# A change to a kernel

A Trainium2 kernel in Tile. Each change is traced through the code before it is run; then its result is given, and at the end why.

## The inputs

The reference program's inputs, by name, type and shape:

~~~text
x: float32 [8, 2048, 64]
adj: int32 [2048, 2048]
L0_gnn_W: float32 [64, 64]
L0_gnn_a: float32 [128, 1]
L0_gnn_node_weights: float32 [2048]
L0_gnn_node_bias: float32 [2048]
L0_gnn_ln_gamma: float32 [64]
L0_gnn_ln_beta: float32 [64]
L1_gnn_w0: float32 [1, 1]
L1_gnn_b0: float32 [1]
L1_gnn_wa: float32 [64]
L1_gnn_ba: float32 [64]
L2_gnn_W_self: float32 [64, 64]
L2_gnn_b_self: float32 [64]
L2_gnn_W_neigh: float32 [64, 64]
L2_gnn_b_neigh: float32 [64]
L2_gnn_ln_gamma: float32 [64]
L2_gnn_ln_beta: float32 [64]
L3_gnn_Wh: float32 [4, 64, 64]
L3_gnn_bh: float32 [4, 64]
L3_gnn_Wo: float32 [64, 256]
L3_gnn_bo: float32 [64]
L3_gnn_gamma: float32 [64]
L3_gnn_beta: float32 [64]
~~~

## The kernel

This version passes the check below. Parts that the changes do not touch are left out, as marked.

~~~python
from contextlib import ExitStack
import concourse.bass as bass
import concourse.tile as tile
from concourse import mybir
from concourse.masks import make_identity
from concourse._compat import with_exitstack
F32 = mybir.dt.float32
BF16 = mybir.dt.bfloat16
F16 = mybir.dt.float16
FP8 = mybir.dt.float8e4
I32 = mybir.dt.int32
U32 = mybir.dt.uint32
# ... lines 13 to 15 left out
PSUM = bass.MemoryType.PSUM
P = 128
# ... lines 18 to 24 left out
def kernel_body(ctx: ExitStack, tc: tile.TileContext, ins: dict, out: bass.AP):
    nc = tc.nc
    x, adj = ins["x"], ins["adj"]
    B, N, D = x.shape
    NT = N // P
    BD = B * D
    NP = B // 2
    CW = 512
    NCH = N // CW
    TPC = CW // P
    HN = ins["L3_gnn_Wh"].shape[0]
    GN = 64
    GB = 32
    NG = P // GN
    GS = 5
    GE = GS * P
    SL = 24
    WINDOWS = [(0, 20), (10, 32), (20, 44), (32, 54), (44, 64)]
    def blocks_of(s):
        a, b = WINDOWS[s]
        return [(k, max(a, k * GB), min(b, (k + 1) * GB)) for k in range(GN // GB) if a < (k + 1) * GB and b > k * GB]
    FIRST_OF = [min(s for s in range(GS) if any(x[0] == k for x in blocks_of(s))) for k in range(GN // GB)]
    LAST_OF = [max(s for s in range(GS) if any(x[0] == k for x in blocks_of(s))) for k in range(GN // GB)]
    TOGETHER = ((0, 3), (1, 4), (2,))
    QS = [(s, x[0]) for s in range(GS) for x in blocks_of(s)]
    NQ = len(QS)
    MID = GS // 2
    FROM = [QS.index((s, WINDOWS[s][0] // GB)) * GB + WINDOWS[s][0] % GB for s in range(GS)]
    def node_block(g, k):
        return slice(g * GN + k * GB, g * GN + (k + 1) * GB)
    const = ctx.enter_context(tc.tile_pool(name="const", bufs=1))
# ... lines 56 to 59 left out
    ones_col = const.tile([P, 1], F32, name="ones_col")
    nc.vector.memset(ones_col, 1.0)
    flag = const.tile([1, 1], I32, name="flag")
    def rows(name, src, pool):
        n = src.shape[0]
        t = pool.tile([P, n], F32, name=name)
        nc.sync.dma_start(t, src.unsqueeze(0).to_broadcast([P, n]))
        return t
    def over(v, shape):
        for _ in shape[1:-1]:
            v = v.unsqueeze(1)
        return v.to_broadcast(shape)
    def along(v):
        return v.unsqueeze(len(v.shape)).to_broadcast([*v.shape, D])
# ... lines 74 to 79 left out
    def transposed(dst, src, psp):
        pt = psp.tile([P, NP, P], F32, name="pt")
        for p in range(NP):
            nc.tensor.transpose(pt[:, p], src[:, 2 * p:2 * p + 2, :].rearrange("p b d -> p (b d)"), ident)
        nc.scalar.copy(dst, pt)
    fast = ExitStack()
    main = fast.enter_context(tc.tile_pool(name="main", bufs=1))
    small = fast.enter_context(tc.tile_pool(name="small", bufs=2))
    dram = fast.enter_context(tc.tile_pool(name="tables", bufs=1, space=bass.MemoryType.DRAM))
# ... lines 89 to 95 left out
        for _ in range(3):
# ... lines 97 to 99 left out
    def norm_stats(chunks):
        n = len(chunks)
        st = small.tile([P, n, NP, 6], F32, name=f"st{n}")
        for c, v in enumerate(chunks):
            for a in range(NP):
                nc.vector.bn_stats(st[:, c, a], v[:, 2 * a:2 * a + 2, :].rearrange("p b d -> p d b"))
        triples = st.rearrange("p n a (k m) -> p (n a k) m", m=3)
        var, rstd, tmp, nmr = (small.tile([P, n * B], F32, name=f"ln_{k}{n}") for k in "vrtm")
        nc.vector.scalar_tensor_tensor(var, triples[:, :, 2], 1.0 / D, eps.to_broadcast(var.shape),
                                       op0=ALU.mult, op1=ALU.add)
        inv_sqrt(rstd, var, tmp)
        nc.vector.scalar_tensor_tensor(nmr, triples[:, :, 1], -1.0, rstd, op0=ALU.mult, op1=ALU.mult)
        return rstd, nmr
    def normed(chunks, stats):
        rstd, nmr = stats
        for c, v in enumerate(chunks):
            for b in range(B):
                k = c * B + b
                nc.scalar.activation(v[:, b], v[:, b], AF.Identity, scale=rstd[:, k:k + 1], bias=nmr[:, k:k + 1])
# ... lines 119 to 124 left out
    X = main.tile([P, NT, B, D], F32, name="X")
# ... lines 126 to 132 left out
    Sel = main.tile([P, NT, NG, NQ, GB], FP8, name="Sel")
# ... lines 134 to 139 left out
    DENSE = 7
    ET = fast.enter_context(tc.tile_pool(name="matrix", bufs=1)).tile([P, NT, DENSE * P], FP8, name="ET")
    def gather(dst, table, it, s, g):
        nc.gpsimd.indirect_dma_start(
            out=dst, out_offset=None, in_=table[:, :],
            in_offset=bass.IndirectOffsetOnAxis(ap=src[:, it, s, g:g + 1], axis=0))
    E = D + 1
# ... lines 147 to 153 left out
    rtab = dram.tile([N + 1, 2 * BD], F32, name="rtab")
    no_row(htab0)
    no_row(rtab)
    l0 = ExitStack()
    wp = l0.enter_context(tc.tile_pool(name="l0w", bufs=1))
# ... lines 159 to 163 left out
    ap_ = adj_.enter_context(tc.tile_pool(name="adjp", bufs=2))
    aps = adj_.enter_context(tc.tile_pool(name="adjps", bufs=2, space=PSUM))
    def load(it):
        at = ap_.tile([P, N], I32, name="at", bufs=3)
# ... lines 168 to 205 left out
    HALF = 2
    def node_products(t0, wk, ps):
        var, rstd, tmp = (wk.tile([P, HALF, B], F32, name=f"h_{k}") for k in "vrt")
        pq = wk.tile([P, HALF, NP, 2, 2], F32, name="pq")
        held = []
# ... lines 211 to 249 left out
    before = aw.tile([P, P], F32, name="before")
    nc.gpsimd.iota(before, pattern=[[1, P]], base=0, channel_multiplier=-1, allow_small_or_imprecise_dtypes=True)
# ... lines 252 to 273 left out
    for it in range(NT):
        at = ats.pop(it) if it in ats else load(it)
        nc.scalar.dma_start(X[:, it], x[:, it * P:(it + 1) * P, :].rearrange("b p d -> p b d"))
        on = ap_.tile([P, N], BF16, name="on")
        nc.scalar.activation(on, at, AF.Sign, bias=minus_half, accum_out=deg[:, it:it + 1])
        key = ap_.tile([P, N], F16, name="key")
# ... lines 280 to 312 left out
        nc.scalar.activation(apart, node_half, AF.Abs, scale=2.0, bias=ends[:, it:it + 1])
        nc.vector.tensor_scalar(SelT[:, it], apart, deg[:, it:it + 1], None, op0=ALU.is_lt, saturate=False)
        pl = plist[:, 1:1 + GS * NG * (SL + 1)].rearrange("p (g l) -> p g l", l=SL + 1)
        ps = plist[:, CW // 2:CW // 2 + GE].rearrange("p (s n) -> p s n", n=P)
# ... lines 317 to 320 left out
        for k in range(GN // GB):
            of = [q for q, x in enumerate(QS) if x[1] == k]
            nc.scalar.activation(Sel[:, it, :, of[0]:of[-1] + 1].rearrange("p g q n -> p q g n"),
                                 ps.rearrange("p s (g k n) -> p s g k n", k=GN // GB, n=GB)[:, FIRST_OF[k]:LAST_OF[k] + 1, :, k],
                                 AF.Copy, saturate=False)
        at_ = ap_.tile([P, GS, NG], F32, name="at_")
        nc.vector.tensor_tensor(at_, place.unsqueeze(2).to_broadcast(at_.shape),
                                pl[:, :, SL].rearrange("p (s g) -> p s g", g=NG), ALU.subtract)
        hit = ap_.tile([P, GS * NG, SL], F32, name="hit")
        nc.vector.tensor_tensor(hit, node_no[:, 0:SL].unsqueeze(1).to_broadcast(hit.shape),
                                at_.rearrange("p s g -> p (s g)").unsqueeze(2).to_broadcast(hit.shape), ALU.subtract)
        nc.vector.scalar_tensor_tensor(hit, hit, 1.0, pl[:, :, 0:SL], op0=ALU.is_equal, op1=ALU.mult)
        nc.vector.tensor_reduce(at_.rearrange("p s g -> p (s g)"), hit, AX.X, ALU.add)
        nc.vector.tensor_scalar(at_, at_, float(N), None, op0=ALU.min)
        nc.vector.tensor_scalar(src[:, it], at_, -1.0, float(N), op0=ALU.mult, op1=ALU.add)
        if it % HALF == HALF - 1:
# ... lines 337 to 344 stand in the diff
    HB = B // 2
    w0 = rows("w0", ins["L1_gnn_w0"].rearrange("a b -> (a b)"), wp)
    bb = rows("bb", ins["L1_gnn_b0"], wp)
    wa = rows("wa", ins["L1_gnn_wa"], wp)
    nc.vector.tensor_scalar_mul(w0, w0, 0.7071067811865476)
# ... lines 350 to 358 left out
    def fetch(it):
# ... lines 360 to 371 left out
        held[it] = hs, pe
    def weights(it):
        hs, pe = held[it]
        wm = wk.tile([P, NG, GS, B], F32, name="wm")
        for g in range(NG):
            nc.vector.tensor_tensor(wm[:, g], pe[:, 0, g], hs[g][:, :, :, 0], ALU.add)
        nc.vector.scalar_tensor_tensor(wm, wm, 0.2, wm, op0=ALU.mult, op1=ALU.max)
        nc.scalar.activation(pe[:, 1], wm, AF.Exp)
    def weigh(it):
        hs, pe = held[it]
        po = ps_o.tile([P, 2, CW], F32, name="po")
        pv = po[:, :, 0:HB * E].rearrange("p j (b e) -> p j b e", e=E)
        for g in range(NG):
            W = wk.tile([P, NQ, B, GB], F32, name="W", bufs=3)
            for k in range(GN // GB):
                of = [q for q, x in enumerate(QS) if x[1] == k]
                ss = [QS[q][0] for q in of]
                shape = [P, len(of), B, GB]
                nc.vector.tensor_tensor(W[:, of[0]:of[-1] + 1], Sel[:, it, g, of[0]:of[-1] + 1].unsqueeze(2).to_broadcast(shape),
                                        pe[:, 1, g, ss[0]:ss[-1] + 1].unsqueeze(3).to_broadcast(shape), ALU.mult)
            for n in range(NQ // 2):
                for t in range(B):
                    j, b = divmod(t, HB)
                    for q in (n, n + NQ // 2):
                        s, k = QS[q]
                        nc.tensor.matmul(pv[node_block(g, k), j, b], W[:, q, t], hs[g][:, s, t, 1:], start=(n == 0 and b == 0),
                                         stop=(n == NQ // 2 - 1 and b == HB - 1))
# ... lines 399 to 406 stand in the diff
    def combine(it):
        po = held.pop(it)
        z = ps_w.tile([P, B, D], F32, name="z")
        nc.vector.tensor_tensor(z.rearrange("p (j b) d -> p j b d", j=2), po[:, :, :, 1:],
                                H[:, it, :, 2:].rearrange("p (j b) d -> p j b d", j=2), ALU.add)
        nc.vector.tensor_tensor(z, z, over(g0, z.shape), ALU.mult)
        nc.vector.tensor_tensor(z, z, over(b0, z.shape), ALU.add)
        e = ps_w.tile([P, B, D], F32, name="e")
        nc.scalar.activation(e, z, AF.Exp)
        zs[it] = z, e
    def activate(it):
        z, e = zs.pop(it)
        nc.vector.scalar_tensor_tensor(X[:, it], e, 1.0, X[:, it], op0=ALU.min, op1=ALU.add)
        nc.vector.scalar_tensor_tensor(X[:, it], z, 0.0, X[:, it], op0=ALU.max, op1=ALU.add)
        if it % 2:
            stats[it - 1] = stats[it] = norm_stats([X[:, it - 1], X[:, it]])
    fs, rs = {}, {}
# ... lines 424 to 435 stand in the diff
        nc.vector.tensor_tensor(e, fs[it].rearrange("p (h b) d -> p h b d", h=2), over(wa, e.shape), ALU.mult)
        nc.scalar.activation(r[:, :, 0], r[:, :, 1], AF.Exp)
    def row_out(it):
        r = rs.pop(it)
        nc.vector.tensor_tensor(r[:, :, 1], fs.pop(it).rearrange("p (h b) d -> p h (b d)", h=2), r[:, :, 0], ALU.mult)
        nc.sync.dma_start(rtab[it * P:(it + 1) * P, :], r.rearrange("p h a n -> p (h a n)"))
# ... lines 442 to 576 stand in the diff
    RD = 2 * HN * NP
    recT = f3w.tile([RD, P], F32, name="recT")
    few = f3w.tile([RD, NT], F32, name="few")
    early = ExitStack()
# ... lines 581 to 588 left out
    mean_row = f3w.tile([P, P], F32, name="mean_row")
    nc.vector.memset(mean_row, 1.0 / (B * P))
    shift = f3w.tile([P, 1], F32, name="shift")
# ... lines 592 to 601 left out
        xTs[it] = hp.tile([P, NP * P], F32, name="xT", bufs=2)
# ... lines 603 to 637 left out
    def set_shifts():
        pm = misc([P, HN])
        nc.tensor.matmul(pm, mean_row, self_sc, start=True, stop=True)
        nc.vector.tensor_scalar(self_sc, pm, -1.0, LEVEL, op0=ALU.mult, op1=ALU.add)
        for h in range(HN):
# ... lines 643 to 695 stand in the diff
        sums, rss, selfs, shown = {}, {}, {}, []
        def newton(st):
            n = st.shape[1]
            triples = st.rearrange("p n a (k m) -> p (n a k) m", m=3)
            var, rstd, tmp, nmr = (small.tile([P, 4 * B], F32, name=f"l2_{k}", bufs=4)[:, 0:n * B] for k in "vrtm")
            nc.vector.scalar_tensor_tensor(var, triples[:, :, 2], 1.0 / D, eps.to_broadcast(var.shape), op0=ALU.mult, op1=ALU.add)
            inv_sqrt(rstd, var, tmp)
            nc.vector.scalar_tensor_tensor(nmr, triples[:, :, 1], -1.0, rstd, op0=ALU.mult, op1=ALU.mult)
            return rstd, nmr
        def take_stats(st, k, v):
            for a in range(NP):
                nc.vector.bn_stats(st[:, k, a], v[:, 2 * a:2 * a + 2, :].rearrange("p b d -> p d b"))
        def scaled(to, v, stats, k, b):
            rstd, nmr = stats
            own = slice(k * B + b, k * B + b + 1)
            nc.scalar.activation(to[:, b], v[:, b], AF.Identity, scale=rstd[:, own], bias=nmr[:, own])
        def both(v, stats, k, b, on_dve):
            rstd, nmr = stats
            for i, b_ in enumerate((b, b + 1, b + B // 2, b + B // 2 + 1)):
                own = slice(k * B + b_, k * B + b_ + 1)
                if i < 4 - on_dve:
                    scaled(v, v, stats, k, b_)
                else:
                    nc.vector.tensor_scalar(v[:, b_], v[:, b_], rstd[:, own], nmr[:, own], op0=ALU.mult, op1=ALU.add)
# ... lines 720 to 722 left out
        def chain(ts, st, left):
            stats = newton(st)
            for _ in range(WAIT if left else 0):
                yield False
# ... lines 727 to 740 stand in the diff
                engine = nc.gpsimd if by_pool else nc.vector
                engine.tensor_tensor(z, z, over(g2, [P, B, D]), ALU.mult)
                engine.tensor_tensor(X[:, t], z, X[:, t], ALU.add)
                if not by_pool:
                    take_stats(st, k, X[:, t])
            if left < 2:
                take_stats(st, 0, X[:, ts[0]])
            stats = newton(st)
            for _ in range(WAIT if left else 0):
                yield False
            for k, t in enumerate(ts):
                for b in range(0, B // 2, 2):
                    both(X[:, t], stats, k, b, 1 if left < 3 else 0)
# ... lines 754 to 757 left out
            show(ts[-1])
        def show(t):
            Xo = ones_x[len(shown) % len(ones_x)]
            shown.append(t)
            nc.gpsimd.tensor_copy(Xo[:, :, 1:], X[:, t, :, 1:])
            nc.sync.dma_start(xtab[t * P:(t + 1) * P, 0:BD // 2], Xo[:, 0:B // 2].rearrange("p b d -> p (b d)"))
            pair_of = xtab[t * P:(t + 1) * P, BD // 2:].rearrange("n (a k d) -> n a k d", k=2, d=D)
            for k_ in range(2):
                nc.sync.dma_start(pair_of[:, :, 1 - k_], Xo[:, B // 2 + k_::2])
        def advance():
            for c in list(chains):
                busy = next(c, None)
                if busy is None:
                    chains.remove(c)
# ... lines 772 to 784 stand in the diff
                together.pop()
                chains.append(chain(ts, st, len(sizes)))
        by_list = list(range(NT - 1, DENSE - 1, -1))
        quads = [(it, c) for it in by_list for c in range(len(TOGETHER))]
        def selection(n):
            if n < len(by_list):
                it = by_list[n]
                selfs[it] = wk.tile([P, NG, NQ, GB], F32, name="self_", bufs=3)
                nc.scalar.activation(selfs[it], Sel[:, it], AF.Copy)
        def fetch(n):
            if n < len(quads):
                it, c = quads[n]
                rss[n] = {}
                for s in TOGETHER[c]:
                    for g in range(NG):
                        rss[n][s, g] = gk.tile([P, BD], F32, name="rs")
                        gather(rss[n][s, g], ytab, it, s, g)
        def add_edges(n):
            it, c = quads[n]
            if c == 0:
                selection(by_list.index(it) + 2)
                sums[it] = pa.tile([P, BD], F32, name="pa")
            for (s, g), rs in rss[n].items():
                for k, _, _ in blocks_of(s):
                    nodes = node_block(g, k)
                    nc.tensor.matmul(sums[it][nodes], selfs[it][:, g, QS.index((s, k))], rs, start=(c == 0), stop=(c == len(TOGETHER) - 1))
            if c == len(TOGETHER) - 1:
                finish(it)
        beside = {**{2 + 4 * h: (prepare, h) for h in range(HN)}, 64: (turn_nodes, 0),
                  **{72 + 8 * h: (own_scores, h) for h in range(HN)}, 104: (set_shifts,)}
        steps = [(it, jt) for it in range(DENSE) for jt in range(NT)]
        LATE, EARLY = 18, 10
        engines = {mybir.EngineType.PE, mybir.EngineType.Activation, mybir.EngineType.DVE, mybir.EngineType.Pool}
        with tc.manual_schedule(engines=engines):
            fetch(0)
            fetch(1)
            selection(0)
            selection(1)
            n = 0
            for k, (it, jt) in enumerate(steps):
# ... lines 825 to 831 stand in the diff
                if k in beside:
                    f, *a = beside[k]
                    f(*a)
                for _ in range(2 if k % 2 == 0 else 1):
                    advance()
                while n < len(quads) and n * (len(steps) - LATE - EARLY) <= (k - LATE) * len(quads):
                    add_edges(n)
                    fetch(n + 2)
                    n += 1
            while chains:
                advance()
    ptab = dram.tile([N, 3 * BD], BF16, name="ptab")
# ... lines 844 to 850 left out
    with early, ExitStack() as heads:
        wk = heads.enter_context(tc.tile_pool(name="f3s", bufs=2))
        gk = heads.enter_context(tc.tile_pool(name="f3g", bufs=11))
        ps_t = heads.enter_context(tc.tile_pool(name="f3pst", bufs=1, space=PSUM))
        ps_s = heads.enter_context(tc.tile_pool(name="f3pss", bufs=2, space=PSUM))
        ps_o = heads.enter_context(tc.tile_pool(name="f3pso", bufs=2, space=PSUM))
# ... lines 857 to 862 left out
        def quarters(W, v, hs):
            pq = ps_s.tile([P, 2, 2, 2, P], F32, name="pscore")
            for n, h in enumerate(hs):
                for k in range(2):
                    own = slice(k * D, (k + 1) * D)
# ... lines 868 to 879 left out
        TURN = (0, 2, 1, 4, 3)
        steps = [(it, g, s) for it in range(NT) for g in range(NG) for s in TURN]
        OPEN, CLOSE = (0, 2), (1, 3)
        def fetch(k):
            it, g, s = steps[k]
            xss[k] = gk.tile([P, BD], F32, name="xs")
            gather(xss[k], xtab, it, s, g)
# ... lines 887 to 908 left out
        def back(k):
            it, g, s = steps[k]
            xs, w = xss.pop(k), ws.pop(k)
            for blk, a, b in blocks_of(s):
                if s == OPEN[blk]:
                    pos[it, g, blk] = ps_o.tile([P, NP, HN, GB], F32, name="po")
                po = pos[it, g, blk]
# ... lines 916 to 933 left out
        def invert(it):
# ... lines 935 to 940 left out
            R = Rs[it] = wk.tile([P, HN, 2, 2, P], F32, name="R", bufs=1)
# ... lines 942 to 946 left out
        def last_invert(it):
# ... lines 948 to 955 left out
            rec = last_recs.rearrange("p h (a k) -> p h a k", k=2)
# ... lines 957 to 965 left out
        def divide(it, h0):
            z = zs[it, h0].rearrange("p j h a n -> p j h (a n)")
            nc.vector.tensor_tensor(z, z, Rs[it][:, h0:h0 + 2].rearrange("p h j a n -> p j h (a n)"), ALU.mult)
        def wo_all(it):
            ph = ps_s.tile([P, 2, CW], F32, name="pscore")
            for h in range(HN):
                z = zs[it, h - h % 2]
                for k in range(2):
                    own = slice(k * D, (k + 1) * D)
# ... lines 975 to 997 left out
        def wo_products(it, h, pool=None):
# ... lines 999 to 1003 left out
        def add_head(it, h, ph):
# ... lines 1005 to 1010 left out
            else:
                so_far = h2s[it]
                h2 = h2s[it] = wk.tile([P, B, D], F32, name="h2")
                HB = B // 2
# ... lines 1015 to 1026 left out
        def pieces(it, eng=nc.gpsimd):
            h2f = h2s[it].rearrange("p b d -> p (b d)")
            hp3 = wk.tile([P, 3, BD], BF16, name="hp3")
            rest = wk.tile([P, BD], F32, name="rest", bufs=1)
            nc.scalar.copy(hp3[:, 0], h2f)
            nc.vector.tensor_tensor(rest, h2f, hp3[:, 0], ALU.subtract)
            nc.scalar.copy(hp3[:, 1], rest)
            eng.tensor_tensor(hp3[:, 2], rest, hp3[:, 1], ALU.subtract)
            nc.sync.dma_start(ptab[it * P:(it + 1) * P, :], hp3.rearrange("p k n -> p (k n)"))
            eng.tensor_tensor(X[:, it], X[:, it], over(b3, [P, B, D]), ALU.add)
# ... lines 1037 to 1039 left out
        def make_bar():
# ... lines 1041 to 1046 left out
            for g in range(NG):
                own = slice(g * GN, (g + 1) * GN)
                for k in range(GN // GB):
                    nc.vector.tensor_copy(bar[own, g, k], not_own[own, k * GB:(k + 1) * GB].unsqueeze(1).to_broadcast([GN, B, GB]))
        def node_side(it, pool, **kw):
            hi = pool.tile([P, 3, BD], BF16, name="hi")
# ... lines 1053 to 1067 left out
        engines = {mybir.EngineType.PE, mybir.EngineType.Activation, mybir.EngineType.DVE, mybir.EngineType.Pool}
        AHEAD = 7
        with tc.manual_schedule(engines=engines):
# ... lines 1071 to 1109 left out
    with ExitStack() as fifth:
        fp = fifth.enter_context(tc.tile_pool(name="f5w", bufs=1))
        gk = fifth.enter_context(tc.tile_pool(name="f5g", bufs=9))
# ... lines 1113 to 1115 left out
        ps_e = fifth.enter_context(tc.tile_pool(name="f5pse", bufs=1, space=PSUM))
        ps_o = fifth.enter_context(tc.tile_pool(name="f5pso", bufs=1, space=PSUM))
        g3 = rows("g3", ins["L3_gnn_gamma"], fp)
        for it in range(2):
# ... lines 1120 to 1125 left out
        hss, hsTs, pes, ws, wxs, zs, stats, sums = ({} for _ in range(8))
        def fetch(u):
            it, s = units[u]
            hs = hss[u] = gk.tile([P, NG, B, E], F32, name="hs")
            for g in range(NG):
                gather(hs[:, g].rearrange("p b e -> p (b e)"), ktab, it, s, g)
# ... lines 1132 to 1192 left out
                sums[it] = ps_o.tile([P, 2, CW], F32, name="po")
# ... lines 1194 to 1210 left out
        def divide(it):
            po = sums.pop(it)[:, :, 0:B // 2 * E].rearrange("p j (a e) -> p j a e", e=2 * E)
            rd = recs[:, it].rearrange("p (j a k) -> p j a k", j=2, a=2)
            for k in range(2):
                nc.vector.reciprocal(rd[:, :, :, k], po[:, :, :, k * (2 * E - 1)])
            z = zs[it] = fk.tile([P, B, D], F32, name="z", bufs=6)
            z4 = z.rearrange("p (j a k) d -> p j a k d", j=2, a=2)
            po = po[:, :, :, 1:1 + P].rearrange("p j a (k d) -> p j a k d", d=D)
            nc.vector.tensor_tensor(z4[:, 0], po[:, 0], along(rd[:, 0]), ALU.mult)
            for k in range(2):
                nc.vector.tensor_tensor(z4[:, 1, :, 1 - k], po[:, 1, :, k], along(rd[:, 1, :, k]), ALU.mult)
            leaky(it)
        def leaky(it):
            nc.vector.scalar_tensor_tensor(zs[it], zs[it], 0.2, zs[it], op0=ALU.mult, op1=ALU.max)
        PAIRED = NT - 2
        triples = {}
        def take_stats(it):
            t0 = it - it % 2 if it < PAIRED else it
            if it == t0:
                triples[t0] = small.tile([P, 2 if it < PAIRED else 1, NP, 6], F32, name=f"st{2 if it < PAIRED else 1}")
            for a in range(NP):
                nc.vector.bn_stats(triples[t0][:, it - t0, a], zs[it][:, 2 * a:2 * a + 2, :].rearrange("p b d -> p d b"))
# ... lines 1233 to 1240 left out
        def normalise(it, b0=0, b1=B):
            t0 = it - it % 2 if it < PAIRED else it
            rstd, nmr = stats[t0]
            for b in range(b0, b1):
                c = (it - t0) * B + b
                v, r, n = zs[it][:, b], rstd[:, c:c + 1], nmr[:, c:c + 1]
                if b % 2 and it >= PAIRED:
                    nc.vector.tensor_scalar(v, v, r, n, op0=ALU.mult, op1=ALU.add)
                else:
                    nc.scalar.activation(v, v, AF.Identity, scale=r, bias=n)
# ... lines 1251 to 1289 left out
        FIRST, TURNED, SCORED = range(3)
# ... lines 1291 to 1317 left out
        with tc.manual_schedule(engines=engines):
# ... lines 1319 to 1343 left out
        nc.tensor.matmul(pb, ones_col, nbad, start=True, stop=True)
# ... lines 1345 to 1349 left out
    with tc.If(bad > 0), ExitStack() as anyway:
        main = anyway.enter_context(tc.tile_pool(name="gmain", bufs=1))
        small = anyway.enter_context(tc.tile_pool(name="gsmall", bufs=2))
# ... lines 1353 to 1360 left out
        X = main.tile([P, NT, B, D], F32, name="X")
# ... lines 1362 to 1367 left out
        r_deg = main.tile([P, NT], F32, name="r_deg")
# ... lines 1369 to 1371 left out
        with tc.tile_pool(name="adjp", bufs=3) as ap_, tc.tile_pool(name="adjps", bufs=4, space=PSUM) as aps:
            for it in range(NT):
                at = ap_.tile([P, N], I32, name="at")
# ... lines 1375 to 1388 left out
                own = ap_.tile([P, P], F32, name="own")
# ... lines 1390 to 1427 left out
            wk = l0.enter_context(tc.tile_pool(name="l0k", bufs=5))
# ... lines 1429 to 1514 left out
                        rec = wk.tile([D, CW], F32, name="rec", tag="t2")
# ... lines 1516 to 1538 left out
            wp = l1.enter_context(tc.tile_pool(name="l1w", bufs=1))
            wk = l1.enter_context(tc.tile_pool(name="l1k", bufs=2))
            ps = l1.enter_context(tc.tile_pool(name="l1ps", bufs=3, space=PSUM))
            pa = l1.enter_context(tc.tile_pool(name="l1pa", bufs=4, space=PSUM))
# ... lines 1543 to 1548 left out
            R = wp.tile([P, NT, 2, 2, HB * D], F32, name="R")
            pc = [pa.tile([1, HB * D], F32, name="pa") for _ in range(2)]
# ... lines 1551 to 1590 left out
                    po = pa.tile([P, 2, HB * D], F32, name="pa")
# ... lines 1592 to 1597 left out
                    rec = wk.tile([P, HB * D], F32, name="rec")
# ... lines 1599 to 1604 left out
            wp = l2.enter_context(tc.tile_pool(name="l2w", bufs=1))
            wk = l2.enter_context(tc.tile_pool(name="l2k", bufs=2))
            ps = l2.enter_context(tc.tile_pool(name="l2ps", bufs=2, space=PSUM))
            pa = l2.enter_context(tc.tile_pool(name="l2pa", bufs=4, space=PSUM))
            Wsn = wp.tile([P, 2, P], F32, name="Wsn")
# ... lines 1610 to 1617 left out
            S = wp.tile([P, NT, B, D], F32, name="S")
            Y = wp.tile([P, NT, BD], F32, name="Y")
            for t in range(NT):
                xT = wk.tile([P, NP, P], F32, name="xT")
                transposed(xT, X[:, t], ps)
                for g in range(NP // 2):
                    py = pa.tile([P, 2, 2, P], F32, name="pa")
# ... lines 1625 to 1634 left out
                po = pa.tile([P, BD], F32, name="pa")
# ... lines 1636 to 1687 left out
            bias = wp.tile([D, HN + 1], F32, name="bias")
# ... lines 1689 to 1706 left out
                    xT = wp.tile([P, N], F32, name="xT")
# ... lines 1708 to 1721 left out
                            nc.tensor.matmul(ph[:, q], state["xT"][k * D:(k + 1) * D, ts],
                                             WhT[k * D:(k + 1) * D, h * D:(h + 1) * D], start=True, stop=True)
# ... lines 1724 to 1742 left out
                        pa = ps_a.tile([P, CW], F32, name="pa")
# ... lines 1744 to 1760 left out
                    po = ps_o.tile([P, CW], F32, name="po")
# ... lines 1762 to 1768 left out
                    rec = wk.tile([D, CW], F32, name="rec", bufs=1)
# ... lines 1770 to 1823 left out
~~~

## The check

Each version is built for the chip and then run in the instruction-level simulator with its race detector on. The run must end, and the outputs must be finite and agree with the reference within bounds. A version can fail by a data race, a semaphore race, a deadlock, NaN or inf, wrong values, a read of memory that it has not written, or a refusal by the build. The simulator fills memory that was never written with NaN and refuses most reads of bytes that still belong to an earlier tile. Tile gives a tile its slot at its first write; tiles of one tag take their slots in the order in which the code first writes them, while other ready work may be reordered; a deadlock over slots is found when the kernel is built.

## Change 1, to the kernel above

~~~diff
--- before.py
+++ after.py
@@ -337,8 +337,9 @@
             node_products(it - HALF + 1, ap_, aps)
     adj_.close()
     rk = l0.enter_context(tc.tile_pool(name="l0r", bufs=4))
-    wk = l0.enter_context(tc.tile_pool(name="l0k", bufs=2))
-    ps_e = l0.enter_context(tc.tile_pool(name="l0pse", bufs=2, space=PSUM))
+    l0k = ExitStack()
+    wk = l0k.enter_context(tc.tile_pool(name="l0k", bufs=2))
+    ps_e = l0k.enter_context(tc.tile_pool(name="l0pse", bufs=2, space=PSUM, side="right"))
     ps_o = l0.enter_context(tc.tile_pool(name="l0pso", bufs=2, space=PSUM))
     ps_w = l0.enter_context(tc.tile_pool(name="l0psw", bufs=1, space=PSUM))
     held, zs, stats = {}, {}, {}
@@ -399,8 +400,11 @@
         held[it] = pv
     def divide(it):
         po = held[it]
-        rd = wk.tile([P, 2, HB], F32, name="rd")
+        rd = rk.tile([P, 2, HB], F32, name="rd", bufs=2)
         nc.vector.reciprocal(rd, po[:, :, :, 0])
+        if it == NT - 1:
+            nc.vector.tensor_tensor(po[:, :, :, 1:], po[:, :, :, 1:], along(rd), ALU.mult)
+            return
         for t in range(B):
             j, b = divmod(t, HB)
             nc.scalar.activation(po[:, j, b, 1:], po[:, j, b, 1:], AF.Copy, scale=rd[:, j, b:b + 1])
@@ -424,12 +428,20 @@
     def normalise(it):
         rstd, nmr = stats.pop(it)
         own = slice(it % 2 * B, it % 2 * B + B)
-        normed([X[:, it]], (rstd[:, own], nmr[:, own]))
+        if it < NT - 2:
+            normed([X[:, it]], (rstd[:, own], nmr[:, own]))
+        else:
+            for b in range(B):
+                v, c = X[:, it, b], it % 2 * B + b
+                if b % 2:
+                    nc.scalar.activation(v, v, AF.Identity, scale=rstd[:, c:c + 1], bias=nmr[:, c:c + 1])
+                else:
+                    nc.vector.tensor_scalar(v, v, rstd[:, c:c + 1], nmr[:, c:c + 1], op0=ALU.mult, op1=ALU.add)
         f = fs[it] = rk.tile([P, B, D], F32, name="f")
         nc.scalar.activation(f, X[:, it], AF.Exp, scale=w0, bias=bb)
-        if it % 2:
-            for t in (it - 1, it):
-                nc.scalar.activation(fs[t], fs[t], AF.Ln, bias=ones_col)
+    def soften(t0):
+        for t in (t0, t0 + 1):
+            nc.scalar.activation(fs[t], fs[t], AF.Ln, bias=ones_col)
     def logits(it):
         r = rs[it] = rk.tile([P, 2, 2, HB * D], F32, name="r")
         e = r[:, :, 1].rearrange("p h (b d) -> p h b d", d=D)
@@ -442,135 +454,252 @@
     engines = {mybir.EngineType.PE, mybir.EngineType.Activation, mybir.EngineType.DVE, mybir.EngineType.Pool}
     with tc.manual_schedule(engines=engines):
         fetch(0)
-        for k in range(NT + 5):
+        for k in range(NT):
             if k + 1 < NT:
                 fetch(k + 1)
-            if k < NT:
-                weights(k)
-            if 1 <= k <= NT:
+            weights(k)
+            if k == NT - 1:
+                weigh(k)
+            if k >= 1:
                 divide(k - 1)
-            if 2 <= k <= NT + 1:
+            if k >= 2:
                 combine(k - 2)
-            if k < NT:
+            if k < NT - 1:
                 weigh(k)
-            if 2 <= k <= NT + 1:
+            if k >= 2:
                 activate(k - 2)
-            if 3 <= k <= NT + 2:
+            if k >= 3:
                 normalise(k - 3)
+                if k % 2 == 0:
+                    soften(k - 4)
             if k % 2 and k >= 5:
                 logits(k - 5)
                 logits(k - 4)
             if k % 2 == 0 and k >= 6:
                 row_out(k - 6)
                 row_out(k - 5)
+    l0k.close()
+    r_stack, l1 = ExitStack(), ExitStack()
+    ra = r_stack.enter_context(tc.tile_pool(name="l1ra", bufs=1, side="right", reuse_waits="tile"))
+    slots = [l1.enter_context(tc.tile_pool(name="l1pa0", bufs=2, space=PSUM, side="right", reuse_waits="tile"))]
+    first_slot = slots[0]
+    R, rfs, sums = {}, {}, {}
+    SOON, FIRST = 5, 3
+    def rows_tile(jt, pool):
+        R[jt] = pool.tile([P, 3, 2, 2, HB * D], BF16, name=f"R{jt}")
+    def load_rows(jt):
+        if jt < NT:
+            rfs[jt] = ra.tile([P, 2 * BD], F32, name="rf", bufs=2)
+            nc.sync.dma_start(rfs[jt], rtab[jt * P:(jt + 1) * P, :])
+    def pieces(jt):
+        if jt < NT:
+            rf = rfs.pop(jt)
+            hi, mid, lo = (R[jt][:, q].rearrange("p h a n -> p (h a n)") for q in range(3))
+            if jt < SOON:
+                nc.gpsimd.tensor_copy(hi, rf)
+                nc.gpsimd.tensor_tensor(rf, rf, hi, ALU.subtract)
+                nc.gpsimd.tensor_copy(mid, rf)
+                nc.gpsimd.tensor_tensor(lo, rf, mid, ALU.subtract)
+                return
+            nc.scalar.copy(hi, rf)
+            nc.vector.tensor_tensor(rf, rf, hi, ALU.subtract)
+            nc.scalar.copy(mid, rf)
+            nc.vector.tensor_tensor(lo, rf, mid, ALU.subtract)
+    def new_sums():
+        pool = slots.pop(0)
+        return pool, [pool.tile([P, 2, HB * D], F32, name="pa") for _ in range(2)]
+    def add_rows(it, jt):
+        if jt == 0:
+            sums[it] = new_sums()
+        po = sums[it][1]
+        for q in range(3):
+            for h in range(2):
+                nc.tensor.matmul(po[h].rearrange("p a f -> p (a f)"), ET[:, jt, it * P:(it + 1) * P],
+                                 R[jt][:, q, h].rearrange("p a f -> p (a f)"),
+                                 start=(jt == 0 and q == 0), stop=(jt == NT - 1 and q == 2))
+    for jt in range(11):
+        rows_tile(jt, ra)
+    with tc.manual_schedule(engines=engines):
+        load_rows(0)
+        load_rows(1)
+        row_out(NT - 6)
+        row_out(NT - 5)
+        for t in range(SOON):
+            pieces(t)
+            load_rows(t + 2)
+            add_rows(0, t)
+        combine(NT - 2)
+        divide(NT - 1)
+        activate(NT - 2)
+        normalise(NT - 3)
+        soften(NT - 4)
+        combine(NT - 1)
+        activate(NT - 1)
+        logits(NT - 4)
+        logits(NT - 3)
+        normalise(NT - 2)
+        normalise(NT - 1)
+        row_out(NT - 4)
+        row_out(NT - 3)
+        soften(NT - 2)
+        for t in (NT - 2, NT - 1):
+            logits(t)
+        for t in (NT - 2, NT - 1):
+            row_out(t)
     l0.close()
-    with ExitStack() as l1:
-        wp = l1.enter_context(tc.tile_pool(name="l1w", bufs=1))
-        wk = l1.enter_context(tc.tile_pool(name="l1k", bufs=2))
-        gk = l1.enter_context(tc.tile_pool(name="l1g", bufs=6))
-        pa = l1.enter_context(tc.tile_pool(name="l1pa", bufs=8, space=PSUM))
-        R = {jt: wp.tile([P, 3, 2, 2, HB * D], BF16, name=f"R{jt}") for jt in reversed(range(NT))}
-        rfs = {}
-        def load_rows(jt):
-            if jt < NT:
-                rfs[jt] = wk.tile([P, 2 * BD], F32, name="rf")
-                nc.sync.dma_start(rfs[jt], rtab[jt * P:(jt + 1) * P, :])
-        def pieces(jt):
-            if jt < NT:
-                rf = rfs.pop(jt)
-                hi, mid, lo = (R[jt][:, q].rearrange("p h a n -> p (h a n)") for q in range(3))
-                nc.scalar.copy(hi, rf)
-                nc.vector.tensor_tensor(rf, rf, hi, ALU.subtract)
-                nc.scalar.copy(mid, rf)
-                nc.vector.tensor_tensor(lo, rf, mid, ALU.subtract)
-        def new_sums():
-            return [pa.tile([P, 2, HB * D], F32, name="pa") for _ in range(2)]
-        def add_rows(po, it, jt):
-            for q in range(3):
-                for h in range(2):
-                    nc.tensor.matmul(po[h].rearrange("p a f -> p (a f)"), ET[:, jt, it * P:(it + 1) * P],
-                                     R[jt][:, q, h].rearrange("p a f -> p (a f)"),
-                                     start=(jt == 0 and q == 0), stop=(jt == NT - 1 and q == 2))
-        done, later, stats = set(), {}, {}
-        def at_step(k, f, *a):
-            later.setdefault(k, []).append((f, a))
-        def finish(it, k):
-            po = sums.pop(it)
-            for h in range(2):
-                rec = wk.tile([P, HB * D], F32, name="rec")
-                nc.vector.reciprocal(rec, po[h][:, 0])
-                nc.vector.tensor_tensor(po[h][:, 1], po[h][:, 1], rec, ALU.mult)
-                Xs = X[:, it, h * HB:(h + 1) * HB, :].rearrange("p b d -> p (b d)")
-                nc.vector.tensor_tensor(Xs, po[h][:, 1], Xs, ALU.add)
-            done.add(it)
-            if it ^ 1 in done:
-                at_step(k + 2, take_stats, it & ~1)
-                at_step(k + 6, scale, it & ~1)
-        def take_stats(t0):
-            stats[t0] = norm_stats([X[:, t0], X[:, t0 + 1]])
-        def scale(t0):
-            normed([X[:, t0], X[:, t0 + 1]], stats.pop(t0))
-        FIRST = 3
-        sums = {}
-        quads = [(it, c) for it in range(NT - 1, DENSE - 1, -1) for c in range(len(TOGETHER))]
-        rss, selfs = {}, {}
-        def fetch(n):
-            if n < len(quads):
-                it, c = quads[n]
-                rss[n] = {}
-                for s in TOGETHER[c]:
-                    for g in range(NG):
-                        rss[n][s, g] = gk.tile([P, 2, BD], F32, name="rs")
-                        gather(rss[n][s, g].rearrange("p h n -> p (h n)"), rtab, it, s, g)
-        def add_edges(n):
-            it, c = quads[n]
-            if c == 0:
-                selfs[it] = wk.tile([P, NG, NQ, GB], F32, name="self_")
-                nc.scalar.activation(selfs[it], Sel[:, it], AF.Copy)
-                sums[it] = new_sums()
-            for h in range(2):
-                for (s, g), rs in rss[n].items():
-                    for k, _, _ in blocks_of(s):
-                        nodes = node_block(g, k)
-                        nc.tensor.matmul(sums[it][h][nodes].rearrange("p a f -> p (a f)"), selfs[it][:, g, QS.index((s, k))],
-                                         rs[:, h], start=(c == 0), stop=(c == len(TOGETHER) - 1))
-        steps = [(it, jt) for jt in range(NT) for it in range(FIRST)] + [(it, jt) for it in range(FIRST, DENSE) for jt in range(NT)]
-        LATE, EARLY = 9, 4
-        engines = {mybir.EngineType.PE, mybir.EngineType.Activation, mybir.EngineType.DVE, mybir.EngineType.Pool}
-        with tc.manual_schedule(engines=engines):
-            load_rows(0)
-            load_rows(1)
-            fetch(0)
-            fetch(1)
-            pieces(0)
-            load_rows(2)
-            pieces(1)
-            load_rows(3)
-            n = 0
-            for k, (it, jt) in enumerate(steps):
-                if k % FIRST == 0 and k < NT * FIRST:
-                    pieces(jt + 2)
-                    load_rows(jt + 4)
-                if jt == 0:
-                    sums[it] = new_sums()
-                add_rows(sums[it], it, jt)
-                if jt == NT - 1:
-                    finish(it, k)
-                while n < len(quads) and n * (len(steps) - LATE - EARLY) <= (k - LATE) * len(quads):
-                    add_edges(n)
-                    if quads[n][1] == len(TOGETHER) - 1:
-                        finish(quads[n][0], k)
-                    fetch(n + 2)
-                    n += 1
-                for f, a in later.pop(k, ()):
-                    f(*a)
-            for k in sorted(later):
-                for f, a in later[k]:
-                    f(*a)
+    rb = r_stack.enter_context(tc.tile_pool(name="l1rb", bufs=1, side="right", reuse_waits="tile"))
+    for jt in range(11, NT):
+        rows_tile(jt, rb)
+    gk = l1.enter_context(tc.tile_pool(name="l1g", bufs=6, reuse_waits="tile"))
+    wk = l1.enter_context(tc.tile_pool(name="l1k", bufs=2, reuse_waits="tile"))
+    slots.append(l1.enter_context(tc.tile_pool(name="l1pa1", bufs=2, space=PSUM, reuse_waits="tile")))
+    last_slots = list(slots[-1:])
+    more = ExitStack()
+    slots += [more.enter_context(tc.tile_pool(name=f"l1pa{k}", bufs=2, space=PSUM, reuse_waits="tile")) for k in (2, 3)]
+    done, later, stats, normal = set(), [], {}, []
+    rss, selfs = {}, {}
+    by_list = list(range(NT - 1, DENSE - 1, -1))
+    quads = [(it, c) for it in by_list for c in range(len(TOGETHER))]
+    def finish(it):
+        pool, po = sums.pop(it)
+        for h in range(2):
+            rec = wk.tile([P, HB * D], F32, name="rec")
+            nc.vector.reciprocal(rec, po[h][:, 0])
+            nc.vector.tensor_tensor(po[h][:, 1], po[h][:, 1], rec, ALU.mult)
+            Xs = X[:, it, h * HB:(h + 1) * HB, :].rearrange("p b d -> p (b d)")
+            nc.vector.tensor_tensor(Xs, po[h][:, 1], Xs, ALU.add)
+        slots.append(pool)
+        done.add(it)
+        if it ^ 1 in done:
+            later.extend([None, (take_stats, it & ~1), None, None, None, (scale, it & ~1)])
+    def take_stats(t0):
+        stats[t0] = norm_stats([X[:, t0], X[:, t0 + 1]])
+    def scale(t0):
+        normed([X[:, t0], X[:, t0 + 1]], stats.pop(t0))
+        normal.extend([t0, t0 + 1])
+    def due():
+        while later:
+            x = later.pop(0)
+            if x is None:
+                return
+            x[0](*x[1:])
+    def selection(n):
+        if n < len(by_list):
+            it = by_list[n]
+            selfs[it] = wk.tile([P, NG, NQ, GB], F32, name="self_", bufs=3)
+            nc.scalar.activation(selfs[it], Sel[:, it], AF.Copy)
+    ahead = [(n, s, g) for n, (it, c) in enumerate(quads) for s in TOGETHER[c] for g in range(NG)]
+    IN_FLIGHT = 6
+    def fetch(count):
+        for n, s, g in ahead[:count]:
+            rs = rss.setdefault(n, {})[s, g] = gk.tile([P, 2, BD], F32, name="rs")
+            gather(rs.rearrange("p h n -> p (h n)"), rtab, quads[n][0], s, g)
+        del ahead[:count]
+    def add_edges(n):
+        it, c = quads[n]
+        if c == 0:
+            selection(by_list.index(it) + 2)
+            sums[it] = new_sums()
+        for h in range(2):
+            for (s, g), rs in rss[n].items():
+                for k, _, _ in blocks_of(s):
+                    nodes = node_block(g, k)
+                    nc.tensor.matmul(sums[it][1][h][nodes].rearrange("p a f -> p (a f)"), selfs[it][:, g, QS.index((s, k))],
+                                     rs[:, h], start=(c == 0), stop=(c == len(TOGETHER) - 1))
+        if c == len(TOGETHER) - 1:
+            finish(it)
+        fetch(len(rss.pop(n)))
+    steps = [(it, jt) for jt in range(SOON) for it in range(1, FIRST)] + \
+            [(it, jt) for jt in range(SOON, NT) for it in range(FIRST)] + [(it, jt) for it in range(FIRST, DENSE) for jt in range(NT)]
+    AMID, LATE = 18, 14
+    n = 0
+    with tc.manual_schedule(engines=engines):
+        fetch(IN_FLIGHT)
+        pieces(SOON)
+        load_rows(SOON + 2)
+        selection(0)
+        selection(1)
+        made = SOON + 1
+        for k, (it, jt) in enumerate(steps):
+            if made < NT and (k % 3 == 2 or jt + 2 >= made):
+                pieces(made)
+                load_rows(made + 2)
+                made += 1
+            add_rows(it, jt)
+            if jt == NT - 1:
+                finish(it)
+            due()
+            if k >= LATE and n < AMID and (k - LATE) * AMID >= n * (len(steps) - LATE):
+                add_edges(n)
+                n += 1
+    more.close()
+    r_stack.close()
+    slots[:] = [first_slot, *last_slots]
+    l2y = ExitStack()
+    wp = l2y.enter_context(tc.tile_pool(name="l2w", bufs=1, side="right", reuse_waits="tile"))
+    turned = ExitStack()
+    tk = turned.enter_context(tc.tile_pool(name="l2t", bufs=2, side="right", reuse_waits="tile"))
+    ps = turned.enter_context(tc.tile_pool(name="l2ps", bufs=2, space=PSUM, reuse_waits="tile"))
+    pa = turned.enter_context(tc.tile_pool(name="l2py", bufs=1, space=PSUM, reuse_waits="tile"))
     xtab = dram.tile([N + 1, BD], F32, name="xtab")
     ytab = dram.tile([N + 1, BD], F32, name="ytab")
     no_row(xtab)
     no_row(ytab)
+    Wsn = wp.tile([P, 2, P], F32, name="Wsn")
+    nc.gpsimd.memset(Wsn, 0.0)
+    for k, w in enumerate(("L2_gnn_W_self", "L2_gnn_W_neigh")):
+        nc.sync.dma_start(Wsn[0:D, k, 0:D], ins[w])
+        nc.sync.dma_start(Wsn[D:P, k, D:P], ins[w])
+    bsn = rows("bs", ins["L2_gnn_b_self"], wp)
+    bn = rows("bn", ins["L2_gnn_b_neigh"], wp)
+    nc.vector.tensor_tensor(bsn, bsn, bn, ALU.add)
+    g2 = rows("g2", ins["L2_gnn_ln_gamma"], wp)
+    b2 = rows("b2", ins["L2_gnn_ln_beta"], wp)
+    S = [wp.tile([P, B, D], F32, name=f"S{t}") for t in range(NT)]
+    Y = [wp.tile([P, 3, NP, P], BF16, name=f"Y{t}") for t in range(NT)]
+    xts = {}
+    def turn_x(t):
+        xts[t] = tk.tile([P, NP, P], F32, name="xT")
+        transposed(xts[t], X[:, t], ps)
+    def products(t):
+        xT = xts.pop(t)
+        py = pa.tile([P, NP, 2, P], F32, name="py")
+        for p in range(NP):
+            nc.tensor.matmul(py[:, p].rearrange("p a n -> p (a n)"), xT[:, p],
+                             Wsn.rearrange("p a n -> p (a n)"), start=True, stop=True)
+        hi, mid, lo = (Y[t][:, k] for k in range(3))
+        y = tk.tile([P, NP, P], F32, name="y", bufs=3)
+        nc.scalar.copy(y, py[:, :, 1])
+        nc.sync.dma_start(ytab[t * P:(t + 1) * P, :], y.rearrange("p a n -> p (a n)"))
+        nc.gpsimd.tensor_copy(hi, y)
+        nc.vector.tensor_tensor(S[t].rearrange("p (q b) d -> p q b d", b=2), py[:, :, 0].rearrange("p q (b d) -> p q b d", d=D),
+                                over(bsn, [P, NP, 2, D]), ALU.add)
+        rest = tk.tile([P, NP, P], F32, name="rest", bufs=3)
+        nc.vector.tensor_tensor(rest, py[:, :, 1], hi, ALU.subtract)
+        nc.scalar.copy(mid, rest)
+        nc.gpsimd.tensor_tensor(lo, rest, mid, ALU.subtract)
+        nc.vector.tensor_tensor(X[:, t], X[:, t], over(b2, [P, B, D]), ALU.add)
+    with tc.manual_schedule(engines=engines):
+        shown, count = [], 0
+        while count < NT:
+            if n < len(quads):
+                add_edges(n)
+                n += 1
+            due()
+            due()
+            if n == len(quads) and not normal and len(shown) == count:
+                while later and not normal:
+                    due()
+            for _ in range(1 if n % 2 else 2):
+                if normal:
+                    t = normal.pop(0)
+                    turn_x(t)
+                    shown.append(t)
+                if count < len(shown) - 1 or (count < len(shown) and not normal):
+                    products(shown[count])
+                    count += 1
+    turned.close()
+    l1.close()
     f3w = fast.enter_context(tc.tile_pool(name="f3w", bufs=1))
     recs = f3w.tile([P, NT, B], F32, name="recs")
     last_recs = f3w.tile([P, HN, B], F32, name="last_recs")
@@ -643,53 +772,14 @@
             for k in range(2):
                 row = slice(k * D, k * D + 1)
                 nc.vector.tensor_copy(G[row, h, row], self_sc[row, h:h + 1])
-    with ExitStack() as l2:
-        wp = l2.enter_context(tc.tile_pool(name="l2w", bufs=1))
+    with l2y, ExitStack() as l2:
         wk = l2.enter_context(tc.tile_pool(name="l2k", bufs=2))
         ps_m = l2.enter_context(tc.tile_pool(name="l2pm", bufs=2, space=PSUM))
-        Wsn = wp.tile([P, 2, P], F32, name="Wsn")
-        nc.gpsimd.memset(Wsn, 0.0)
-        for k, w in enumerate(("L2_gnn_W_self", "L2_gnn_W_neigh")):
-            nc.sync.dma_start(Wsn[0:D, k, 0:D], ins[w])
-            nc.sync.dma_start(Wsn[D:P, k, D:P], ins[w])
-        bsn = rows("bs", ins["L2_gnn_b_self"], wp)
-        bn = rows("bn", ins["L2_gnn_b_neigh"], wp)
-        nc.vector.tensor_tensor(bsn, bsn, bn, ALU.add)
-        g2 = rows("g2", ins["L2_gnn_ln_gamma"], wp)
-        b2 = rows("b2", ins["L2_gnn_ln_beta"], wp)
         for h in range(HN):
             load_weights(h)
-        r_deg = wp.tile([P, NT], F32, name="r_deg")
+        r_deg = f3w.tile([P, NT], F32, name="r_deg")
         nc.vector.tensor_scalar(r_deg, deg, 1.0, None, op0=ALU.max)
         nc.vector.reciprocal(r_deg, r_deg)
-        S = wp.tile([P, NT, B, D], F32, name="S")
-        Y = wp.tile([P, NT, 3, NP, P], BF16, name="Y")
-        by_matrix, by_list = list(range(DENSE)), list(range(NT - 1, DENSE - 1, -1))
-        turns = by_matrix[:3] + [t for k in range(0, NT - DENSE, 2) for t in by_list[k:k + 2] + by_matrix[k + 3:k + 5]]
-        turns = sorted(range(NT), key=lambda t: turns.index(t) if t in turns else NT)
-        with ExitStack() as turned:
-            tk = turned.enter_context(tc.tile_pool(name="l2t", bufs=2))
-            ps = turned.enter_context(tc.tile_pool(name="l2ps", bufs=2, space=PSUM))
-            pa = turned.enter_context(tc.tile_pool(name="l2py", bufs=2, space=PSUM))
-            for t in turns:
-                xT = tk.tile([P, NP, P], F32, name="xT")
-                transposed(xT, X[:, t], ps)
-                py = pa.tile([P, NP, 2, P], F32, name="py")
-                for p in range(NP):
-                    nc.tensor.matmul(py[:, p].rearrange("p a n -> p (a n)"), xT[:, p],
-                                     Wsn.rearrange("p a n -> p (a n)"), start=True, stop=True)
-                hi, mid, lo = (Y[:, t, k] for k in range(3))
-                y = tk.tile([P, NP, P], F32, name="y", bufs=3)
-                nc.scalar.copy(y, py[:, :, 1])
-                nc.sync.dma_start(ytab[t * P:(t + 1) * P, :], y.rearrange("p a n -> p (a n)"))
-                nc.gpsimd.tensor_copy(hi, y)
-                nc.vector.tensor_tensor(S[:, t].rearrange("p (q b) d -> p q b d", b=2), py[:, :, 0].rearrange("p q (b d) -> p q b d", d=D),
-                                        over(bsn, [P, NP, 2, D]), ALU.add)
-                rest = tk.tile([P, NP, P], F32, name="rest", bufs=3)
-                nc.vector.tensor_tensor(rest, py[:, :, 1], hi, ALU.subtract)
-                nc.scalar.copy(mid, rest)
-                nc.gpsimd.tensor_tensor(lo, rest, mid, ALU.subtract)
-                nc.vector.tensor_tensor(X[:, t], X[:, t], over(b2, [P, B, D]), ALU.add)
         gk = l2.enter_context(tc.tile_pool(name="l2g", bufs=8))
         pa = l2.enter_context(tc.tile_pool(name="l2pa", bufs=4, space=PSUM))
         pz = l2.enter_context(tc.tile_pool(name="l2pz", bufs=2, space=PSUM))
@@ -727,14 +817,14 @@
             st = small.tile([P, 4, NP, 6], F32, name="l2_sx")[:, 0:len(ts)]
             for k, t in enumerate(ts):
                 if left < 2:
-                    z = S[:, t]
+                    z = S[t]
                     for b in range(0, B // 2, 2):
                         both(z, stats, k, b, 1)
                         yield True
                 else:
                     z = pz.tile([P, B, D], F32, name="z")
                     for b in range(B):
-                        scaled(z, S[:, t], stats, k, b)
+                        scaled(z, S[t], stats, k, b)
                         if b % 2:
                             yield True
                 by_pool = left < 2 and k == 0
@@ -772,13 +862,13 @@
                 elif busy:
                     return
         def finish(it):
-            sf = S[:, it].rearrange("p b d -> p (b d)")
+            sf = S[it].rearrange("p b d -> p (b d)")
             nc.vector.scalar_tensor_tensor(sf, sums.pop(it), r_deg[:, it:it + 1], sf, op0=ALU.mult, op1=ALU.add)
             nc.vector.tensor_scalar(sf, sf, 0.0, None, op0=ALU.max)
             if not together:
                 together.append((small.tile([P, 4, NP, 6], F32, name="l2_st")[:, 0:sizes[0]], []))
             st, ts = together[0]
-            take_stats(st, len(ts), S[:, it])
+            take_stats(st, len(ts), S[it])
             ts.append(it)
             if len(ts) == sizes[0]:
                 sizes.pop(0)
@@ -825,7 +915,7 @@
                 if jt == 0:
                     sums[it] = pa.tile([P, BD], F32, name="pa")
                 for q in range(3):
-                    nc.tensor.matmul(sums[it], ET[:, jt, it * P:(it + 1) * P], Y[:, jt, q].rearrange("p a n -> p (a n)"),
+                    nc.tensor.matmul(sums[it], ET[:, jt, it * P:(it + 1) * P], Y[jt][:, q].rearrange("p a n -> p (a n)"),
                                      start=(jt == 0 and q == 0), stop=(jt == NT - 1 and q == 2))
                 if jt == NT - 1:
                     finish(it)
~~~

### Trace

1. Inventory, in diff order.
   - Hunk 1: `wk` and `ps_e` move to a stack `l0k`; `ps_e` goes to the right side.
   - Hunk 2: `rd` moves to `rk` with `bufs=2`; the last `divide` is one VectorE multiply in PSUM.
   - Hunk 3: `normalise` splits its last two tiles between ScalarE and VectorE; `Ln` moves to `soften`.
   - Hunk 4: the layer-0 loop ends at `NT`, and its tail overlaps the first `add_rows(0, t)`. R tiles go to `ra`/`rb`, and sums go to four two-bank pools in `slots`. Gathers go through `ahead`, and the layer-2 products overlap the last nine edge units.
   - Hunks 5 to 8: `S` and `Y` become lists, `r_deg` goes to `f3w`, and `l2y` holds `wp`.

2. Sizes. `po` as `[P, BD]` in one bank and NP tiles of 128 give BD=512, B=8, D=64, HB=4. `range(11, NT)` and the sizes fit NT=16, which is taken here. NQ: windows give 1+1+2+1+1=6.

3. Is every layer-0 stage run once, in order?
   - The loop k=0..15 covers divide 0..14, combine and activate 0..13, and normalise 0..12.
   - `soften(k-4)` runs at k=4..14, giving pairs 0..10. `normalise(1)` comes just before `soften(0)` at k=4.
   - Logits at k=5..15 cover 0..11; row_out at k=6..14 covers 0..9.
   - The tail does row_out 10, 11; combine 14; divide 15; activate 14; normalise 13; soften 12; combine 15; activate 15; logits 12, 13; normalise 14, 15; row_out 12, 13; soften 14; logits and row_out 14, 15.
   - Nothing is missed. `divide(14)` at k=15 precedes `combine(14)`.

4. At k=15 `weigh(15)` comes before `combine(13)`, yet `po` has two buffers. Does that lock?
   - po(15) takes the slot of po(13), whose last reader is `combine(13)`, later in the code.
   - TensorE waits there. VectorE goes on: W numbers 30 and 31 take slots of 27 and 28, whose matmuls belong to tiles 13 and 14 and stand ahead of tile 15 on TensorE. Then come the reciprocal of 14 and `combine(13)`.
   - `combine(13)` needs the scaling of 13 (k=14) and `z`, freed by `activate(12)` at k=14. None of these needs a matmul of 15.
   - The slot is given at the first write, a matmul of 15, and none of these needs it, so the wait has no cycle.

5. Ring depth in `rk`. f(12) takes f(8)'s slot, released by `row_out(8)` at k=14. f(14) and f(15) need row_out 10 and 11, first in the tail. r(14) needs `row_out(10)` too. Two `rd` buffers suffice, since each is consumed inside its `divide`.

6. Operands. `tensor_tensor(po[..1:], po[..1:], along(rd))` has one PSUM input and one SBUF input and an F32 output; the Trainium skill's PSUM page allows at most one tensor input from PSUM. In `normalise` the column c is `it % 2 * B + b`, the same scalar as `rstd[:, own]` gave. The Pool split in `pieces` touches only SBUF (`rf`, `hi`, `mid`, `lo`), each lane on its own partitions.

7. PSUM banks. Layer 0: `pe` is 640 B, 2 banks; `po` 2×2; `z` and `e` 1 each; total 8. Closing `l0k` frees the right two, which `l1pa0` takes. Later 4 pools × 2 = 8. After `more.close()`: 4, plus `pt` 2×1, plus `py` 4096 B = 2, total 8. All fit exactly.

8. Could `more.close()` drop sums still open?
   - Steps number 10+33+64=107. Unit n runs when (k-14)*18 >= n*93.
   - Unit 0 at k=14, 2 at 25, 5 at 40, 17 at k=102. So n=18, six whole lists, before the close; `finish` has run for all of them and for dense tiles 0..6.
   - `slots`: pa0 holds sum 0, pa1 and pa2 hold 1 and 2, pa3 the list. Unit 3 at k=30 finds pa3 returned at k=25. Never empty at a pop. After the close, `first_slot` and pa1 are both free.

9. R pieces before use. Pieces 0..4 run in the tail, 5 before the loop, 6 at k=2, 7 at 5, 8 at 8, then one every third step, up to 15 at k=29, when jt is 11. `rf` has two buffers: each load follows a `pieces` that frees its slot. Row tiles read early (0 to 6) had been stored by `row_out`; later ones too.

10. Gathers. Six in flight; a triple of units takes 4, 4, 2. Start: unit 0 whole, two of unit 1. After unit 0: unit 1 whole and unit 2 whole. After unit 1: unit 2 and 3; after 2: unit 3 and half of 4; after 3: 4 and 5. Each unit is complete when used. `selfs` with three buffers holds index i to i+2, and i+3 waits on a consumed one.

11. Accumulation. Unit c=0 holds s=0 (block 0) and s=3 (block 1), so each quadrant gets one `start` per bank. Dense sums start only at jt=0, q=0, each half in its own bank.

12. `later` is one serial queue, so only one `stats` pair from layer 1 is alive at a time, within `small`'s two buffers. In the last loop a lag of two leads to `products` of the older tile, so `xT` with two buffers suffices. When edges end, the inner `while` drains `later`; count reaches 16. `products` adds `b2` to X[t] after its transpose has read it, a tracked order.

13. Stack order. Right SBUF: `ra`, `rb` close before `wp`, `tk`; `tk` closes before `wp`. Left: `more` before `l1`, `turned` before `l1`. Whether other left pools of layer 0 were opened after `wk` lies in the left-out lines 350 to 358.

14. Space. Right side in layer 1: 16×6144+8192=106496 B; layer-2 set: 32768+49152+1024+1024+16384=100352 B, smaller. Layer 1 grows by 1536 B overall. In the tail `ra` (75776 B) sits beside layer 0's remaining pools; that total cannot be formed, as their lines are left out.

15. Names. `g2`, `b2`, `bsn`, `S[t]`, `Y[jt]`, `r_deg` exist before use; `by_list`, `quads`, `fetch` are redefined in layer 2. `ytab` is written whole before its gathers.

16. Weighing. No failure followed from the printed lines. The riskiest new access is po(15)'s first write ahead of `combine(13)`; it closes because `combine(13)` on VectorE needs no tile-15 matmul. Remaining doubt is the unseen space total and pool order. The forecast is a pass.

Verdict before the run: it passes the check (chance of passing: 80 in 100).

### Result

The version passed the check.

## Why change 1 passed

A near version deadlocked:

~~~text
DeadlockException: Deadlock detected!
Tile rs_6996 (needed by I-6999, InstDMACopy from kernel.py::143) is waiting for a slot of tag 'rs' (without tag= or offset=, a tile's tag is its name) of pool 'l1g' (bufs=6); all of that tag's slots are held by rs_6934, rs_6938, rs_6942, rs_6946, rs_6988, rs_6992.
Tile py_7058 (needed by I-7059, InstMatmult from kernel.py::670) is waiting for a slot of tag 'py' (without tag= or offset=, a tile's tag is its name) of pool 'l2py' (bufs=1); all of that tag's slots are held by py_7036.
If the tiles on a line above must be live at the same time, raise bufs= for their tag or give some of them another tag.
[cut]
~~~

From that version to this one:

~~~diff
--- before.py
+++ after.py
@@ -589,12 +589,11 @@
             selfs[it] = wk.tile([P, NG, NQ, GB], F32, name="self_", bufs=3)
             nc.scalar.activation(selfs[it], Sel[:, it], AF.Copy)
-    def fetch(n):
-        if n < len(quads):
-            it, c = quads[n]
-            rss[n] = {}
-            for s in TOGETHER[c]:
-                for g in range(NG):
-                    rss[n][s, g] = gk.tile([P, 2, BD], F32, name="rs")
-                    gather(rss[n][s, g].rearrange("p h n -> p (h n)"), rtab, it, s, g)
+    ahead = [(n, s, g) for n, (it, c) in enumerate(quads) for s in TOGETHER[c] for g in range(NG)]
+    IN_FLIGHT = 6
+    def fetch(count):
+        for n, s, g in ahead[:count]:
+            rs = rss.setdefault(n, {})[s, g] = gk.tile([P, 2, BD], F32, name="rs")
+            gather(rs.rearrange("p h n -> p (h n)"), rtab, quads[n][0], s, g)
+        del ahead[:count]
     def add_edges(n):
         it, c = quads[n]
@@ -610,5 +609,5 @@
         if c == len(TOGETHER) - 1:
             finish(it)
-        fetch(n + 2)
+        fetch(len(rss.pop(n)))
     steps = [(it, jt) for jt in range(SOON) for it in range(1, FIRST)] + \
             [(it, jt) for jt in range(SOON, NT) for it in range(FIRST)] + [(it, jt) for it in range(FIRST, DENSE) for jt in range(NT)]
@@ -616,6 +615,5 @@
     n = 0
     with tc.manual_schedule(engines=engines):
-        fetch(0)
-        fetch(1)
+        fetch(IN_FLIGHT)
         pieces(SOON)
         load_rows(SOON + 2)
~~~

The easiest place to break is Pool's in-order queue in the final block. There `products` puts `nc.gpsimd.tensor_copy(hi, y)` behind the gathers, and VectorE's `rest` reads `py` only after `hi` exists. `l2py` has one buffer, so the next `py` matmul on TensorE waits for that.

The near version called `fetch(n + 2)` after each unit. Units need 4, 4 and 2 tiles, so it could ask for eight against `bufs=6`. Its message shows `rs_6996` waiting while six are held: likely a whole four-tile unit plus two of the next. Those slots are freed only by the next `add_edges` matmuls, which stand behind `py_7058` on TensorE. `py_7058` waits for `py_7036`, likely held until Pool's `hi` copy, stuck behind the gather.

This version issues `fetch(IN_FLIGHT)` with six, then `fetch(len(rss.pop(n)))`: exactly as many gathers as the unit just issued releases. So a gather waits only on matmuls already issued, never on later ones, and Pool always reaches `hi`. The deciding rule is slots against engine order, from the message and the code.

The kernel before the change also used `fetch(n + 2)` with six buffers. There the printed lines of its layer-1 block put only gathers on Pool (`inv_sqrt` is left out), and the `py` products came after that block closed.

On a chip. No chip run of this version is shown, and a pass in the simulator leaves that open.

The trace in hindsight. The forecast was right. Step 10 came closest: its in-flight counts (4+2, 4+2, 2+4, 4+2, 4+2) recount correctly and match six buffers. It asked only whether each unit is complete when used, though, not what Pool or TensorE would wait for behind a gather. Step 12 checked `xT` but not the single `py` buffer and its tie to Pool. Step 16 named po(15) as the riskiest place, while the near run shows the gather ring beside `products` was tighter. Steps 13 and 14 leaned on left-out lines for pool order and space; the pass settles that the pools fit and close in a legal order.

To carry over. When work of one phase is overlapped with gathers on the same Pool queue, count the gathers requested ahead against `bufs`, and check that each waits only on slot releases already issued on TensorE before any matmul that depends on later Pool work.
